# A change to a kernel

A Trainium2 kernel in raw Bass. Each change is traced through the code before it is run; then its result is given, and at the end why.

## The inputs

From the reference program:

~~~python
kernel_name = 'mk_perceiver_d4_seqx_r8_a6d029'
~~~

The reference program's inputs, by name, type and shape:

~~~text
x: float32 [32, 32, 128]
ctx_1024: float32 [32, 257, 128]
fside_Bx16xSxS2_0: float32 [32, 16, 32, 257]
mask_BxS2_bk1: bool [32, 257]
L0_xattn_Wk: float32 [128, 128]
L0_xattn_Wv: float32 [128, 128]
L0_xattn_bv: float32 [128]
L0_xattn_Wq: float32 [128, 128]
L0_xattn_bq: float32 [128]
L0_xattn_Wo: float32 [128, 128]
L0_xattn_bo: float32 [128]
L0_attn_Wq: float32 [128, 128]
L0_attn_Wk: float32 [128, 128]
L0_attn_Wv: float32 [128, 128]
L0_attn_Wg: float32 [128, 128]
L0_attn_Wo: float32 [128, 128]
L0_attn_gamma: float32 [128]
L0_attn_beta: float32 [128]
L0_ffn_Wg: float32 [128, 8]
L0_ffn_Ws1: float32 [128, 256]
L0_ffn_Ws3: float32 [128, 256]
L0_ffn_Ws2: float32 [256, 128]
L0_ffn_We1: float32 [8, 128, 256]
L0_ffn_We3: float32 [8, 128, 256]
L0_ffn_We2: float32 [8, 256, 128]
L1_xattn_Wq: float32 [128, 1024]
L1_xattn_Wkv: float32 [128, 2048]
L1_xattn_Wo: float32 [1024, 128]
L1_xattn_bo: float32 [128]
L1_attn_wq: float32 [128, 128]
L1_attn_wk: float32 [32, 128]
L1_attn_wv: float32 [32, 128]
L1_attn_wo: float32 [128, 128]
L1_ffn_gate_w: float32 [128, 4]
L1_ffn_gate_b: float32 [4]
L1_ffn_dp_w1: float32 [128, 64]
L1_ffn_dp_b1: float32 [64]
L1_ffn_dp_w2: float32 [64, 1]
L1_ffn_dp_b2: float32 [1]
L1_ffn_ew1: float32 [4, 128, 256]
L1_ffn_eb1: float32 [4, 256]
L1_ffn_ew2: float32 [4, 256, 128]
L1_ffn_eb2: float32 [4, 128]
L2_xattn_Wq: float32 [128, 128]
L2_xattn_Wk: float32 [128, 128]
L2_xattn_Wv: float32 [128, 128]
L2_xattn_Wo: float32 [128, 128]
L2_xattn_W1: float32 [512, 128]
L2_xattn_b1: float32 [512]
L2_xattn_W2: float32 [128, 512]
L2_xattn_b2: float32 [128]
L2_xattn_g1: float32 [128]
L2_xattn_be1: float32 [128]
L2_xattn_g2: float32 [128]
L2_xattn_be2: float32 [128]
L2_attn_Wq: float32 [128, 128]
L2_attn_bq: float32 [128]
L2_attn_Wk: float32 [128, 128]
L2_attn_bk: float32 [128]
L2_attn_Wv: float32 [128, 128]
L2_attn_bv: float32 [128]
L2_attn_Wo: float32 [128, 128]
L2_attn_bo: float32 [128]
L2_attn_rel_bias: float32 [32, 16]
L2_attn_W1: float32 [128, 128]
L2_attn_b1: float32 [128]
L2_attn_W2: float32 [128, 128]
L2_attn_b2: float32 [128]
L2_ffn_Wg: float32 [4, 128, 4]
L2_ffn_bg: float32 [4, 4]
L2_ffn_W1: float32 [4, 128, 512]
L2_ffn_b1: float32 [4, 512]
L2_ffn_W2: float32 [4, 512, 128]
L2_ffn_b2: float32 [4, 128]
L3_xattn_Wq: float32 [128, 128]
L3_xattn_bq: float32 [128]
L3_xattn_Wk: float32 [128, 128]
L3_xattn_bk: float32 [128]
L3_xattn_Wv: float32 [128, 128]
L3_xattn_bv: float32 [128]
L3_xattn_Wo: float32 [128, 128]
L3_xattn_bo: float32 [128]
L3_attn_W_qkv: float32 [384, 128]
L3_attn_W_proj: float32 [128, 128]
L3_attn_b_proj: float32 [128]
L3_attn_ln_gamma: float32 [128]
L3_attn_ln_beta: float32 [128]
L3_attn_spatial_centers: float32 [128, 2]
L3_ffn_U1: float32 [128, 32]
L3_ffn_V1: float32 [32, 512]
L3_ffn_b1: float32 [512]
L3_ffn_U2: float32 [512, 32]
L3_ffn_V2: float32 [32, 128]
L3_ffn_b2: float32 [128]
~~~

## The kernel

This version passes the check below. Parts that the changes do not touch are left out, as marked.

~~~python
from contextlib import ExitStack
import concourse.bass as bass
from concourse import mybir
F32 = mybir.dt.float32
I32 = mybir.dt.int32
ALU = mybir.AluOpType
ACT = mybir.ActivationFunctionType
AX = mybir.AxisListType.X
P = 128
B = 32
S = 32
NT = B * S // P
# ... lines 13 to 24 left out
def weight_plan():
    groups = {
        "first": [("ident", 128), ("l0x_q", 128), ("l0x_k", 128), ("l0x_v", 128), ("l0x_o", 128),
                  ("cols", 64)],
# ... lines 29 to 47 left out
SPANS, WTOTAL = weight_plan()
# ... lines 49 to 55 left out
FF_UNITS = {"l0f": (0, 9), "l1f": (9, 4), "l2x": (13, 2), "l2f": (15, 8), "l3f": (23, 2)}
# ... lines 57 to 64 left out
    def up(self, name, k=1):
        self.n[name] = self.n.get(name, 0) + k
        return self.value(name)
# ... lines 68 to 81 left out
def perceiver(nc, ctxT, ctxN, fside, mask, wpack, wrows, l1x_w, units, relb, x_in, out):
    ctx = ExitStack()
    with ctx:
        def sb(name, shape, dt=F32):
            return ctx.enter_context(nc.sbuf_tensor(name, shape, dt))
        W = sb("W", [P, WTOTAL])
# ... lines 88 to 90 left out
        XNT = sb("XNT", [P, TOK])
# ... lines 92 to 95 left out
        ACC = sb("ACC", [P, NT, P])
# ... lines 97 to 102 left out
        SM = sb("SM", [P, 1456])
        AR = sb("AR", [P, 18432])
        MK = sb("MK", [P, 3, B], I32)
        PS = ctx.enter_context(nc.psum_tensor("PS", [P, 8, 512], F32))
        PSF = PS[:, :, :].rearrange("p b n -> p (b n)")
        def w(name):
            a, n = SPANS[name]
            return W[:, a:a + n]
# ... lines 111 to 116 left out
        def col(name, n=1):
            a = SPANS["cols"][0] + COLS[name]
            return W[:, a:a + n]
        def ar(a, n):
            return AR[:, a:a + n]
        ident = w("ident")
        eps_col = SM[:, 504:505]
        z_scale, z_shift = SM[:, 506:507], SM[:, 507:508]
        names = """act_ran dve_ran pool_ran
# ... lines 126 to 132 left out
            l0a_mm l0a_act l0a_gate l0a_qk l0a_ksum
            gate_mm gate_hidden gate_entropy gate_shift gate_act expert_weights
            up_ready act_half h_ready down_ready down_used
            y_w_ready y_w_taken yq_ready yq_taken ys_ready yclip yexp yu_ready yu_taken yt_ready yt_taken
# ... lines 137 to 143 left out
            pair_staged pair_staged_d pair_v pair_q pair_landed pair_out_landed pair_out_pool bias_turned bias_taken_r""".split()
        sig = {n: ctx.enter_context(nc.semaphore(n)) for n in names}
# ... lines 146 to 212 left out
        second = SM[:, 728:736]
# ... lines 214 to 240 left out
        LAYERS_FF = {
            "l0f": (True, ACT.Silu, True), "l1f": (False, ACT.Relu, True),
# ... lines 243 to 245 left out
        def _(sp):
            seen = Tally(sp)
            sp.dma_start(X[:, :, :], x_in).then_inc(sig["x_landed"], 16)
            a, cols = SPANS["group_first"]
            sp.dma_start(W[:, a:a + cols], wpack[:, a:a + cols]).then_inc(sig["w_first"], 16)
            sp.dma_start(c_last, ctxN[:, 2 * P:KEYS, 0:P].rearrange("b j f -> b (j f)"))\
                .then_inc(sig["last_landed"], 16)
            def load_units(layer, trips=1):
# ... lines 254 to 261 left out
                if layer == "l0f":
# ... lines 263 to 300 left out
            load_units("l0f")
# ... lines 302 to 318 left out
            load_units("l1f")
# ... lines 320 to 332 left out
                          lambda i: [x_load(i * 4 + (4 + k), k, True, with_bias) for k in range(4)])
                seen.up("xmax", 8)
                seen.up("xs_ready", 8)
            sp.wait_ge(sig["yu_ready"], seen.up("yu_ready", 0))
            x_loads(True)
            load_units("l2x")
            sp.wait_ge(sig["pair_staged"], 2)
            sp.wait_ge(sig["pair_staged_d"], 1)
            for u in range(1, H, 2):
                sp.dma_start(*to_pairs(u)).then_inc(sig["pair_landed"], 16)
            sp.wait_ge(sig["c_out"], seen.up("c_out", 4))
            for u in range(6, 11):
                sp.dma_start(*to_tokens(u)).then_inc(sig["pair_out_landed"], 16)
            load_units("l2f")
            sp.wait_ge(sig["xmax"], seen.up("xmax", 0))
            sp.wait_ge(sig["xs_ready"], seen.up("xs_ready", 0))
            x_loads(False)
            load_units("l3f")
            for hh, ready in enumerate(("out_a", "out_d")):
                sp.wait_ge(sig[ready], 1)
                sp.dma_start(out[:, 4 * hh:4 * hh + 4, :], X[:, 4 * hh:4 * hh + 4, :]).then_inc(sig["out_landed"], 16)
            sp.wait_ge(sig["out_landed"], 32)
        @block.tensor
        def _(pe):
            seen = Tally(pe)
            bank = lambda k: PS[:, k, :]
            def turn(src, ready="norm"):
                for t in range(NT):
                    if ready == "norm":
                        name = "norm_act" if t < 4 else "norm_ready"
                        pe.wait_ge(sig[name], seen.up(name))
                    elif ready and t % 4 == 0:
                        pe.wait_ge(sig[ready], seen.up(ready))
# ... lines 366 to 371 stand in the diff
            def x_written(hh, k):
                pe.wait_ge(sig[("x_half_a", "x_half_d")[hh]], k)
            def carry(src):
                for hh in range(2):
                    pe.matmul(bank(6 + hh), ident, flat(src)[:, 512 * hh:512 * hh + 512], start=True, stop=False,
                              skip_group_check=True)
            def wide(k, weight, src, fresh=False):
                for hh in range(2):
                    if fresh:
                        half_taken(hh)
                    m = pe.matmul(bank(k + hh), weight, src[:, 512 * hh:512 * hh + 512], start=True, stop=True)
                return m
            def project(src, weight, halves=None):
                for t in range(NT):
                    if halves and t % 4 == 0:
                        halves(t // 4)
                    m = pe.matmul(PS[:, 6 + t // 4, 128 * (t % 4):128 * (t % 4) + 128],
                                  src[:, P * t:P * t + P], weight, start=False, stop=True, skip_group_check=True)
                    if t % 4 == 3:
                        m.then_inc(sig["proj_ready"], 1)
            def ff(layer, src, gates=None, second=False, close=True):
                gated = LAYERS_FF[layer][0]
                u0, nu = FF_UNITS[layer]
                def up(q, hh, first=False):
                    if hh == 0:
                        pe.wait_ge(sig[f"unit_landed{q}"], seen.up(f"unit_landed{q}", 16))
                    for c in range(2):
                        if not first:
                            pe.wait_ge(sig["h_ready"], seen.up("h_ready"))
                        m = pe.matmul(bank(2 * c), WB[:, q, 128 * c:128 * c + 128],
                                      src[:, 512 * hh:512 * hh + 512], start=True, stop=True)
                        if gated:
                            m = pe.matmul(bank(2 * c + 1), WB[:, q, UNIT + 128 * c:UNIT + 128 * c + 128],
                                          src[:, 512 * hh:512 * hh + 512], start=True, stop=True)
                        m.then_inc(sig["up_ready"], 1)
# ... lines 407 to 416 left out
                if not second:
                    half_taken(0)
                if gated and not second:
                    half_taken(1)
                up(0, 0, first=True)
                if not gated and not second:
                    half_taken(1)
                if gates:
                    gates()
                up(0, 1)
                down(0, 0, first=True)
                up(1, 0)
                down(0, 1, first=True)
                def body(i):
                    up(1, 1)
                    down(1, 0)
                    up(0, 0)
                    down(1, 1)
                    up(0, 1)
                    down(0, 0)
                    up(1, 0)
                    down(0, 1)
                trips = (nu - 2) // 2
                if trips > 0:
                    seen.loop(trips, {"unit_landed0": 16, "unit_landed1": 16, "h_ready": 8, "down_used": 4}, body)
                up(1, 1)
                down(1, 0)
                if nu % 2:
                    up(0, 0)
                    down(1, 1)
                    up(0, 1)
                    down(0, 0)
                    pe.wait_ge(sig["h_ready"], seen.up("h_ready", 2))
                    down(0, 1)
                else:
                    pe.wait_ge(sig["h_ready"], seen.up("h_ready", 2))
                    down(1, 1)
                if close:
                    pe.wait_ge(sig["down_used"], seen.up("down_used", 2))
# ... lines 456 to 461 stand in the diff
            wide(4, w("l0x_k"), l0_qt).then_inc(sig["lin_ready"], 1)
            def l0_front(s, q):
                pe.wait_ge(sig[f"ctx_landed{q}"], seen.up(f"ctx_landed{q}", 16))
                pe.wait_ge(sig["l0s_staged"], seen.up("l0s_staged"))
                for j in range(4):
                    m = pe.matmul(PS[32 * j:32 * j + 32, 0, 0:KEYS], l0_qs[q][:, 32 * j:32 * j + 32],
                                  l0_cT[q][:, j, 0:KEYS], start=True, stop=True)
                m.then_inc(sig["l0s_scores"], 1)
            def l0_turn(q):
                pe.wait_ge(sig["l0s_exp"], seen.up("l0s_exp"))
                for c in range(2):
                    m = pe.transpose(PS[:, 1, 128 * c:128 * c + 128], l0_p[q][:, 128 * c:128 * c + 128], ident)
                m = pe.transpose(PS[0:1, 1, 256:384], l0_p[q][:, 256:257], ident)
                m.then_inc(sig["l0s_pt"], 1)
            def l0_values(s, q):
                pe.wait_ge(sig["l0s_pt_taken"], seen.up("l0s_pt_taken"))
                if not (isinstance(s, int) and s == 0):
                    pe.wait_ge(sig["l0s_u_taken"], seen.up("l0s_u_taken"))
                pe.wait_ge(sig[f"ctx_rows_landed{q}"], seen.up(f"ctx_rows_landed{q}", 48))
                for c in range(3):
                    for j in range(4):
                        k = slice(0, P) if c < 2 else slice(0, 1)
                        rows = l0_cn[q][:, j, c, 0:P] if c < 2 else l0_cl[q][0:1, j, 0:P]
                        m = pe.matmul(PS[32 * j:32 * j + 32, 2, 0:P], l0_pt[q][k, c, 32 * j:32 * j + 32], rows,
                                      start=(c == 0), stop=(c == 2), skip_group_check=True)
                m.then_inc(sig["l0s_u"], 1)
            def l0_step(s, q):
                l0_turn(q)
                l0_front(s + 1, 1 - q)
                l0_values(s, q)
            l0_front(0, 0)
            l0_step(0, 0)
            seen.loop(L0X_STEPS // 2 - 1, {"ctx_landed0": 16, "ctx_landed1": 16, "ctx_rows_landed0": 48,
                                           "ctx_rows_landed1": 48} | {k: 2 for k in (
                "l0s_staged", "l0s_exp", "l0s_pt_taken", "l0s_u_taken")},
                      lambda i: (l0_step(i * 2 + 1, 1), l0_step(i * 2 + 2, 0)))
            l0_turn(1)
            l0_values(L0X_STEPS - 1, 1)
            pe.wait_ge(sig["l0s_u_taken"], seen.up("l0s_u_taken"))
            turn(l0_u.rearrange("p (t n) -> p t n", t=NT), None)
            pe.wait_ge(sig["bias_ready"], 1)
            carry(X)
# ... lines 504 to 509 stand in the diff
                if t % 4 == 0:
                    half_taken(t // 4)
                if t in (2, 3):
# ... lines 513 to 519 stand in the diff
            m.then_inc(sig["l0a_ksum"], 1)
            def weight_products(m_out):
                for odd in range(2):
                    r = slice(64 * odd, 64 * odd + 64)
                    for k in range(2):
                        for e in range(4):
                            m = pe.matmul(PS[:, 2 + 2 * odd + k, 128 * e:128 * e + 128],
                                          y_w[r, 2 * m_out, 4 * k + e, :], y_w[r, 2 * m_out + 1, 4 * k + e, :],
                                          start=True, stop=True)
                        m.then_inc(sig["y_w_ready"], 1)
            pe.wait_ge(sig["l1x_w_landed"], 16)
# ... lines 531 to 543 stand in the diff
                if t % 4 == 0:
                    half_taken(t // 4)
# ... lines 546 to 552 stand in the diff
                if j >= 2:
                    pe.wait_ge(sig["yq_taken"], seen.up("yq_taken"))
                elif j == 1 and not (isinstance(c, int) and c < 2):
                    pe.wait_ge(sig["yo_taken"], seen.up("yo_taken"))
                for e in range(4):
                    m = pe.matmul(PS[:, 7 * (j % 2), P * e:P * e + P], y_A[:, y_at(4 * j + e), :],
                                  XNT[:, bass.ds(c * P, P)], start=True, stop=True)
                m.then_inc(sig["yq_ready"], 1)
            def y_s(k, first):
                pe.wait_ge(sig[f"ctx_landed{k}"], seen.up(f"ctx_landed{k}", 48))
                if k == 0:
                    pe.wait_ge(sig["yq_taken"], seen.up("yq_taken", 2))
                if not (first and k == 0):
                    pe.wait_ge(sig["yclip"], seen.up("yclip"))
                rhs = y_Q[:, k, :, :].rearrange("p h n -> p (h n)")
                for c in range(2):
                    m = pe.matmul(bank(1 + c), c_T[k][:, P * c:P * c + P], rhs, start=True, stop=True)
                m.then_inc(sig["ys_ready"], 1)
            def y_l(first):
                if not first:
                    pe.wait_ge(sig["yl_clip"], seen.up("yl_clip"))
                for k in range(4):
                    m = pe.matmul(PS[32 * k:32 * k + 32, 3, :], c_lastT,
                                  y_Q[:, k, :, :].rearrange("p h n -> p (h n)"), start=True, stop=True,
                                  skip_group_check=True)
                m.then_inc(sig["yl_mm"], 1)
            def y_lt():
                pe.wait_ge(sig["yl_copied"], seen.up("yl_copied"))
                for g in range(HG):
                    m = pe.transpose(PS[:, 3, P * g:P * g + P], y_S[:, P * g:P * g + P], ident)
                m.then_inc(sig["yl_turned"], 1)
            def y_t(k):
                pe.wait_ge(sig["yu_taken"], seen.up("yu_taken"))
                if k > 0:
                    pe.wait_ge(sig["yt_taken"], seen.up("yt_taken"))
                for g in range(HG):
                    m = pe.transpose(PS[:, 6, P * g:P * g + P], y_U[:, g, :], ident)
# ... lines 590 to 640 left out
            pe.matmul(bank(6), ident, flat(X)[:, 0:512], start=True, stop=False, skip_group_check=True)
            pe.wait_ge(sig["yo_taken"], seen.up("yo_taken"))
            def second_half(hh):
                if hh:
                    pe.matmul(bank(7), ident, flat(X)[:, 512:1024], start=True, stop=False, skip_group_check=True)
            project(OT, ident, second_half)
            def c_scores(half, query, causal):
                out = lambda b, g: PS[32 * b:32 * b + 32, 4 * half + g, :]
                def hide(g):
                    r = slice(32 * g, 32 * g + 32)
                    for b in range(4):
                        pe.matmul(out(b, g).rearrange("p (m k) -> p m k", k=32), ident[r, r],
                                  w("causal")[r].unsqueeze(1).broadcast_to([32, 16, 32]), start=True, stop=False,
                                  skip_group_check=True)
# ... lines 655 to 660 left out
                for g in range(HG):
# ... lines 662 to 666 left out
                    for tt in range(4):
                        for b in range(4):
                            n = 16 * half + 4 * tt + b
                            m = pe.matmul(out(b, g)[:, P * tt:P * tt + P], query(n)[r], c_kb[r, P * n:P * n + P],
                                          start=not causal, stop=True, skip_group_check=True)
                    m.then_inc(sig["c_scores"], 1)
            def c_values(half, source, weight):
                by_head = weight.rearrange("p (g h d) -> p h g d", g=HG, h=4)
                for i in range(16):
                    for h in range(4):
                        m = pe.matmul(PS[32 * h:32 * h + 32, 6 + half, 32 * i:32 * i + 32]
                                      .rearrange("p (g d) -> p g d", g=HG),
                                      source(16 * half + i), by_head[:, h], start=True, stop=True,
                                      skip_group_check=True)
                m.then_inc(sig["cv_ready"], 1)
            def c_turn(u, to=None):
                pe.wait_ge(sig["c_exp"], seen.up("c_exp"))
                for tt in range(4):
                    m = pe.transpose(PS[:, u if to is None else to, P * tt:P * tt + P], c_p[u][:, P * tt:P * tt + P],
                                     ident)
                m.then_inc(sig["c_turned"], 1)
            def c_pair_bias(half):
                for i in range(16):
                    tt, b = i // 4, i % 4
                    for g in range(HG):
                        at = P * (16 * half + i) + 32 * g
                        pe.matmul(PS[32 * g:32 * g + 32, 2 + half, 32 * i:32 * i + 32], c_vb[:, at:at + 32],
                                  c_rt[:, P * tt + 32 * b:P * tt + 32 * b + 32], start=True, stop=True,
                                  skip_group_check=True)
            def c_weigh(u):
# ... lines 697 to 700 left out
                for i in range(16):
                    tt, b = i // 4, i % 4
                    for v in (u, u + 1):
                        g = v % 4
                        at = P * (16 * half + i) + 32 * g
                        m = pe.matmul(PS[32 * g:32 * g + 32, 4 * half, 32 * i:32 * i + 32], c_vb[:, at:at + 32],
                                      c_pt[v][:, P * tt + 32 * b:P * tt + 32 * b + 32], start=True, stop=True,
                                      skip_group_check=True)
                if u % 4 == 2:
                    m.then_inc(sig["c_values"], 1)
            def c_turn_sums(half):
                pe.wait_ge(sig["c_rec"], seen.up("c_rec"))
                pe.transpose(PS[0:64, 4 * half + 1, 0:P], c_sum[half], ident).then_inc(sig["c_rec_turned"], 1)
            def c_spread(half):
# ... lines 715 to 717 left out
                for tt in range(4):
                    m = pe.matmul(PS[:, 4 * half + 1, P * tt:P * tt + P], c_select[0:64, P * tt:P * tt + P],
                                  c_recT[half][0:64, :], start=True, stop=True, skip_group_check=True)
# ... lines 721 to 723 left out
            def fill(hh, src):
                pe.matmul(bank(6 + hh), ident, flat(src)[:, 512 * hh:512 * hh + 512], start=True, stop=False,
                          skip_group_check=True)
            def project_half(hh, weight):
                for t in range(4 * hh, 4 * hh + 4):
                    m = pe.matmul(PS[:, 6 + hh, P * (t % 4):P * (t % 4) + P], OT[:, P * t:P * t + P], weight,
                                  start=False, stop=True, skip_group_check=True)
                m.then_inc(sig["proj_ready"], 1)
            def self_attention(q, k, v, o, wrote, causal, bias=None):
# ... lines 733 to 736 left out
                    pe.matmul(bank(k), weight, XNT[:, 512 * hh:512 * hh + 512], start=True, stop=True)\
                        .then_inc(sig[name], 1)
                turn(XN)
                half_taken(0)
                one(4, 0, "ck_ready", w(k))
                one(5, 0, "cq_ready", w(q))
                half_taken(1)
                c_scores(0, query, causal)
                one(4, 1, "ck_ready", w(k))
                one(5, 1, "cq_ready", w(q))
                c_turn(0)
                x_written(0, wrote)
                c_values(0, token, w(v))
                c_turn(1)
                x_written(1, wrote)
                c_values(1, token, w(v))
                c_scores(1, query, causal)
                c_turn(2)
                c_weigh(0)
                c_turn(3)
                c_turn(4)
                c_weigh(2)
                c_turn_sums(0)
                c_turn(5)
                c_spread(0)
                c_turn(6, 2)
                if bias:
                    pe.wait_ge(sig["bias_ready"], bias)
                fill(0, X)
                c_weigh(4)
                c_turn(7, 3)
                fill(1, X)
                out_taken(0)
                project_half(0, w(o))
# ... lines 771 to 778 stand in the diff
                value = lambda n: c_v[:, 32 * n:32 * n + 32]
                for tt in range(4):
                    m = pe.transpose(PS[:, 0, P * tt:P * tt + P], r_table[:, P * tt:P * tt + P], ident)
                m.then_inc(sig["bias_turned"], 1)
                for half in range(2):
                    pe.wait_ge(sig["pair_v"], half + 1)
                    c_values(half, value, ident)
                pe.wait_ge(sig["ck_taken_d"], 1)
                pe.wait_ge(sig["bias_taken_r"], 1)
                c_scores(0, query, False)
                pe.wait_ge(sig["ck_taken_p"], 1)
                pe.wait_ge(sig["pair_q"], 1)
                c_scores(1, query, False)
                c_turn(0)
                c_turn(1)
                c_turn(2)
                c_turn(3)
                c_weigh(0)
                c_turn(4)
                c_weigh(2)
                c_pair_bias(0)
                c_turn_sums(0)
                c_turn(5)
                c_spread(0)
                c_turn(6)
                c_weigh(4)
                c_turn(7)
                c_pair_bias(1)
                c_turn_sums(1)
                c_weigh(6)
                c_spread(1)
            kq_waits = {}
            pe.wait_ge(sig["w_l1"], 16)
            self_attention("l1a_q", "l1a_k", "l1a_v", "l1a_o", 3, True)
            turn(XN)
            x_written(0, 4)
            for t in range(NT):
                if t % 4 == 0:
                    half_taken(t // 4)
                m = pe.matmul(PS[:, 6, 4 * t:4 * t + 4], XNT[:, P * t:P * t + P], w("l1f_gate"),
                              start=True, stop=True)
            for hh in range(2):
# ... lines 821 to 833 stand in the diff
                    pe.wait_ge(sig[f"ctx_landed{k}"], seen.up(f"ctx_landed{k}", 32 if biased else 16))
                    if not first:
                        pe.wait_ge(sig["xv_taken"], seen.up("xv_taken"))
                    pe.matmul(PS[:, 0, 0:KEYS], w(kname), c_T[k][:, 0:KEYS], start=True, stop=True)\
                        .then_inc(sig["xk_ready"], 1)
                def x_values(k):
                    pe.wait_ge(sig["xk_taken"], seen.up("xk_taken"))
                    for c in range(2):
                        m = pe.matmul(PS[:, 0, P * c:P * c + P], c_T[k][:, P * c:P * c + P], w(vname),
                                      start=True, stop=True)
                    m.then_inc(sig["xv_ready"], 1)
                def x_score(q, g, first):
                    if not first and biased and g % 2 == 0:
                        pe.wait_ge(sig["xmax"], seen.up("xmax"))
                    if not first and not biased and g < 2:
                        pe.wait_ge(sig["xexp"], seen.up("xexp"))
                    m = pe.matmul(PS[:, 2 + g, 0:KEYS], x_qb[q][:, P * g:P * g + P], x_k[q], start=True, stop=True)
                    if g % 2:
                        m.then_inc(sig["xs_ready"], 1)
                def x_turn(q, pair, last=False):
                    if biased or last or pair:
                        pe.wait_ge(sig["xexp"], seen.up("xexp", 2))
                    for c in range(2):
                        for g in (2 * pair, 2 * pair + 1):
                            m = pe.transpose(PS[:, 6 + pair, 256 * c + P * (g % 2):256 * c + P * (g % 2) + P],
                                             x_p[q][:, g, P * c:P * c + P], ident)
                    m.then_inc(sig["xpt_ready"], 1)
                def x_pv(k, first=False, last=False):
                    q = k % 2
                    if last:
                        pe.wait_ge(sig["xv_taken"], seen.up("xv_taken"))
                    pe.wait_ge(sig["xsum_spread"], seen.up("xsum_spread", 2))
                    pe.wait_ge(sig["xpt_a"], seen.up("xpt_a"))
                    pe.wait_ge(sig["xpt_d"], seen.up("xpt_d"))
                    if not first:
                        pe.wait_ge(sig["xt_ready"], seen.up("xt_ready", 3))
                    for g in range(HG):
                        pe.matmul(PS[32 * g:32 * g + 32, 1, 384:448], sel,
                                  x_m[q][:, g, :, :].rearrange("p a f -> p (a f)"), start=True, stop=True,
                                  skip_group_check=True)
                    for c in range(2):
                        for g in range(HG):
                            m = pe.matmul(PS[32 * g:32 * g + 32, 1, 256:384], x_v[k][:, c, 32 * g:32 * g + 32],
                                          x_pt[:, c, P * g:P * g + P], start=(c == 0), stop=(c == 1),
                                          skip_group_check=True)
# ... lines 879 to 889 left out
                        if not start:
                            x_turn(1 - q, 1)
                        x_score(q, 2, start)
                        x_score(q, 3, start)
                        if not end:
                            x_values((k + 1) % 4)
                        if not start:
                            x_pv((k - 1) % 4, first and k == 1)
                if biased:
                    pe.wait_ge(sig["rows_landed"], 16)
                    for k, name in enumerate(("l2x_g1", "l2x_be1")):
                        pe.transpose(PS[:, 7, P + P * k:2 * P + P * k], row(name), ident)
                pe.matmul(PS[:, 7, 0:32], w(vname), c_lastT, start=True, stop=True).then_inc(sig["vlast_ready"], 1)
                x_keys(0, True)
                x_values(0)
                pe.wait_ge(sig["vlast_taken"], seen.up("vlast_taken"))
                x_four(first=True)
                seen.loop(B // 4 - 2, {f"ctx_landed{k}": 32 if biased else 16 for k in range(4)} |
                          ({"xmax": 8} if biased else {}) |
                          {"xexp": 16, "xsum_spread": 8, "xt_ready": 12} |
                          {k: 4 for k in "xk_taken xv_taken xqb xpt_a xpt_d".split()}, lambda i: x_four())
                x_four(last=True)
                x_turn(1, 0, last=True)
                x_turn(1, 1, last=True)
                x_pv(3, last=True)
                seen.up("xt_ready", 3)
                seen.up("xmax", 2 if biased else 2 * B)
                if bias:
                    pe.wait_ge(sig["bias_ready"], bias)
                carry(src)
                pe.wait_ge(sig["x_out"], seen.up("x_out", B if biased else B + 1))
            pe.wait_ge(sig["w_l2"], 16)
            turn(XN)
# ... lines 923 to 930 stand in the diff
            pe.wait_ge(sig["acc_ready"], 1)
            wide(2, w("l2a_q"), XNT, True).then_inc(sig["lin_ready"], 1)
            wide(4, w("l2a_k"), XNT).then_inc(sig["lin_ready"], 1)
            wide(6, w("l2a_v"), XNT).then_inc(sig["lin_ready"], 1)
            pair_attention()
            pe.wait_ge(sig["c_pt_taken"], 16)
            pe.wait_ge(sig["y_ready"], 1)
# ... lines 938 to 943 stand in the diff
            turn(Z)
            for hh in range(2):
                half_taken(hh)
                pe.matmul(bank(2 + hh), w("l2a_w1"), ZT[:, 512 * hh:512 * hh + 512], start=True, stop=True)\
                    .then_inc(sig["lin_ready"], 1)
            pe.wait_ge(sig["acc_ready"], 2)
            carry(ACC)
            def hidden(hh):
# ... lines 952 to 957 stand in the diff
                turn(XN) if r == 0 else turn(ACC, "down_used")
                src = XNT if r == 0 else ZT
                def gates():
                    for t in range(NT):
                        m = pe.matmul(PS[:, 6, 4 * t:4 * t + 4], src[:, P * t:P * t + P],
                                      w("l2f_gate")[:, 4 * r:4 * r + 4], start=True, stop=True)
                    m.then_inc(sig["gate_mm"], 1)
# ... lines 965 to 975 stand in the diff
                half_taken(hh)
                pe.matmul(bank(2 + hh), w("l3f_u1"), XNT[:, 512 * hh:512 * hh + 512], start=True, stop=True)\
                    .then_inc(sig["lin_ready"], 1)
            hidden(0)
            hidden(1)
            ff("l3f", f_pt, second=True, close=False)
            pe.wait_ge(sig["bias_ready"], 11)
            x_written(0, 6)
            x_written(1, 6)
            carry(X)
            turn(ACC, "down_used")
            project(ZT, w("l3f_v2"), half_taken)
        @block.scalar
        def _(act):
            seen = Tally(act)
            def f(o, i, fn=ACT.Identity, **k):
                return act.activation(o, i, fn, **k)
            def prepare(fn):
                f(SM[:, 592:593], ident[:, 0:1], fn).then_inc(sig["act_ran"], 1)
                act.wait_ge(sig["act_ran"], seen.up("act_ran"))
            def norm(src, dst, eps=eps_col):
                prepare(ACT.Sqrt)
                def root(hh):
                    act.wait_ge(sig["var_ready"], seen.up("var_ready"))
                    f(SD[:, 0, 4 * hh:4 * hh + 4], MV[:, 4 * hh:4 * hh + 4, 1], ACT.Sqrt, bias=eps)\
                        .then_inc(sig["std_ready"], 1)
                    act.wait_ge(sig["std_ready"], seen.up("std_ready"))
                def tile(t):
                    f(dst[:, t, :], src(t), bias=SD[:, 2, t:t + 1], scale=SD[:, 1, t:t + 1])\
                        .then_inc(sig["norm_act"], 1)
                    seen.up("norm_act")
                root(0)
                act.wait_ge(sig["shift_ready"], seen.up("shift_ready"))
# ... lines 1009 to 1023 left out
            def ff(layer, gates=None):
                gated, fn, _ = LAYERS_FF[layer]
                nu = FF_UNITS[layer][1]
                def half(q, hh, landed=False):
                    if gated:
                        for c in range(2):
                            act.wait_ge(sig["up_ready"], seen.up("up_ready"))
                            if not landed:
                                act.wait_ge(sig["h_ready"], seen.up("h_ready"))
                            f(f_s[c], PS[:, 2 * c, :], fn).then_inc(sig["act_half"], 1)
                            act.wait_ge(sig["act_half"], seen.up("act_half"))
                        return
                    for c in range(2):
                        act.wait_ge(sig["up_ready"], seen.up("up_ready"))
                        if c == 0 and not landed:
                            act.wait_ge(sig["down_ready"], seen.up("down_ready"))
                        f(f_h[hh][:, c, :], PS[:, 2 * c, :], fn,
                                 bias=WB[:, q, 3 * UNIT + c:3 * UNIT + c + 1]).then_inc(sig["h_ready"], 1)
                        act.wait_ge(sig["h_ready"], seen.up("h_ready"))
                half(0, 0, True)
                half(0, 1, not gated)
                if gates:
                    gates()
                trips = (nu - 2) // 2
                if trips > 0:
                    def body(i):
                        for q in (1, 0):
                            for hh in range(2):
                                half(q, hh)
                    per = {"up_ready": 8, "act_half": 8, "h_ready": 8} if gated else \
                        {"up_ready": 8, "h_ready": 8, "down_ready": 4}
                    seen.loop(trips, per, body)
                half(1, 0)
                half(1, 1)
                if nu % 2:
                    half(0, 0)
                    half(0, 1)
                if gated:
                    seen.up("h_ready", 2)
                    seen.up("down_ready", 2 * nu)
                else:
                    seen.up("down_ready", 2)
# ... lines 1066 to 1076 left out
                if not (isinstance(s, int) and s < 2):
                    act.wait_ge(sig["l0s_pt"], seen.up("l0s_pt"))
                f(l0_p[q], PS[:, 0, 0:KEYS], ACT.Exp, bias=l0_neg[q], accum_out=l0_sum[q]).then_inc(sig["l0s_exp"], 1)
                act.wait_ge(sig["l0s_exp"], seen.up("l0s_exp"))
            l0_exp(0, 0)
            l0_exp(1, 1)
            seen.loop(L0X_STEPS // 2 - 1, {"l0s_max": 2, "l0s_pt": 2, "l0s_exp": 2},
                   lambda i: (l0_exp(None, 0), l0_exp(None, 1)))
            seen.up("l0s_pt", 2)
            turned(l0_ut)
            act.wait_ge(sig["lin_ready"], seen.up("lin_ready"))
            f(l0_ct, PSF[:, 2048:3072], bias=col("l0x_bv")).then_inc(sig["lin_taken"], 1)
            act.wait_ge(sig["lin_taken"], seen.up("lin_taken"))
            norm(carried_tile, XN)
            turned(XNT[:, :], ACT.Exp, True)
            le = ar(2048, 2048).rearrange("p (t n) -> p t n", t=NT)
            lvg = ar(4096, 2048).rearrange("p (c t n) -> p t c n", c=2, t=NT)
            for hh in range(2):
                t4 = slice(4 * hh, 4 * hh + 4)
                b4 = slice(4 - 4 * hh, 8 - 4 * hh)
                act.wait_ge(sig["l0a_mm"], seen.up("l0a_mm", 4))
                f(le[:, t4, :], PS[:, b4, 0:256], ACT.Exp).then_inc(sig["act_ran"], 1)
                act.wait_ge(sig["act_ran"], seen.up("act_ran"))
                act.copy(lvg[:, t4], PS[:, b4, 256:512].rearrange("p t (c n) -> p t c n", c=2))\
                    .then_inc(sig["l0a_act"], 1)
                act.wait_ge(sig["l0a_act"], seen.up("l0a_act"))
            f(ar(5120, 1024), ar(5120, 1024), ACT.Silu).then_inc(sig["l0a_gate"], 1)
            act.wait_ge(sig["l0a_gate"], seen.up("l0a_gate"))
            def weight_products(m_out):
                dst, scale = ((y_A, float(DH1) ** -0.5), (y_M, 1.0))[m_out]
                for k in range(4):
                    act.wait_ge(sig["y_w_ready"], seen.up("y_w_ready"))
                    f(dst[:, 4 * k:4 * k + 4, :], PS[:, 2 + k, :].rearrange("p (h n) -> p h n", h=4),
# ... lines 1110 to 1118 stand in the diff
            f(g_e, PS[:, 6, 0:64], ACT.Sigmoid).then_inc(sig["gate_act"], 1)
            act.wait_ge(sig["gate_act"], seen.up("gate_act"))
            ff("l0f")
            norm(tile_of(X), XN)
            turned(XNT[:, :], ACT.Exp)
            def y_q(j, first):
                act.wait_ge(sig["yq_ready"], seen.up("yq_ready"))
                if j == 0 and not first:
                    act.wait_ge(sig["ys_ready"], seen.up("ys_ready", 4))
                act.copy(y_Q[:, :, 4 * j:4 * j + 4, :],
                         PS[:, 7 * (j % 2), :].rearrange("p (h b n) -> p b h n", h=4, b=4))\
                             .then_inc(sig["yq_taken"], 1)
                act.wait_ge(sig["yq_taken"], seen.up("yq_taken"))
            def y_exp(k, first):
                q = k % 2
                act.wait_ge(sig["yclip"], seen.up("yclip"))
                if not (first and k < 2):
                    act.wait_ge(sig["yu_ready"], seen.up("yu_ready"))
                f(y_P[q], y_C, ACT.Exp).then_inc(sig["yexp"], 1)
                act.wait_ge(sig["yexp"], seen.up("yexp"))
            def y_last_copy():
                act.wait_ge(sig["yl_mm"], seen.up("yl_mm"))
                act.copy(y_S, PS[:, 3, :]).then_inc(sig["yl_copied"], 1)
                act.wait_ge(sig["yl_copied"], seen.up("yl_copied"))
            def y_last_exp(first):
                act.wait_ge(sig["yl_clip"], seen.up("yl_clip"))
                if not first:
                    act.wait_ge(sig["yl_ready"], seen.up("yl_ready", 4))
                f(y_pl, y_lc, ACT.Exp).then_inc(sig["yl_exp"], 1)
                act.wait_ge(sig["yl_exp"], seen.up("yl_exp"))
            def y_t(k, first):
                act.wait_ge(sig["yt_ready"], seen.up("yt_ready"))
                if k == 0 and not first:
# ... lines 1152 to 1211 left out
            def self_attention(scale, second_norm=False):
                norm(carried_tile, XN)
                turned(XNT[:, :])
                if second_norm:
                    act.wait_ge(sig["second_var"], 1)
                    f(second, second, ACT.Sqrt, bias=eps_col).then_inc(sig["second_std"], 1)
# ... lines 1218 to 1264 left out
            ff("l1f")
# ... lines 1266 to 1305 left out
            ff("l2x")
# ... lines 1307 to 1317 left out
            for u in range(0, H, 2):
                act.dma_start(*to_pairs(u)).then_inc(sig["pair_landed"], 16)
# ... lines 1320 to 1322 left out
            act.wait_ge(sig["pair_landed"], 16 * H)
# ... lines 1324 to 1357 left out
            for r in range(4):
                turned(XNT[:, :] if r == 0 else ZT[:, :], LAYERS_FF["l2f"][1])
                ff("l2f", gate_exp)
# ... lines 1361 to 1370 left out
            ff("l3f")
# ... lines 1372 to 1376 left out
        def _(dve):
# ... lines 1378 to 1467 left out
            def ff(layer, into=ACC, middle=None):
                gated, _, weighed = LAYERS_FF[layer]
# ... lines 1470 to 1510 left out
                else:
# ... lines 1512 to 1522 left out
                    elif layer == "l1f":
# ... lines 1524 to 1592 left out
            for hh in range(2):
# ... lines 1594 to 1596 left out
                dve.wait_ge(sig["l0a_act"], seen.up("l0a_act"))
# ... lines 1598 to 1600 left out
                dve.scalar_tensor_tensor(out=ar(0, 2048)[:, s], in0=ar(2048, 2048)[:, s], scalar=1.0,
                                         in1=ar(0, 2048)[:, s], op0=ALU.min, op1=ALU.add).then_inc(sig["l0a_qk"], 1)
                dve.wait_ge(sig["l0a_qk"], seen.up("l0a_qk"))
# ... lines 1604 to 1652 left out
            ff("l0f", into=X)
# ... lines 1654 to 1807 left out
            ff("l1f", into=X, middle=lambda: expert_biases(X))
# ... lines 1809 to 1905 left out
            ff("l2x")
# ... lines 1907 to 1926 left out
            dve.wait_ge(sig["pair_landed"], 16 * H)
# ... lines 1928 to 1962 left out
            for r in range(4):
# ... lines 1964 to 1979 left out
                ff("l2f", into, middle=lambda: expert_biases(into))
# ... lines 1981 to 1986 left out
            tt(second, MV[:, :, 1], SD[:, 1, :], ALU.mult).then_inc(sig["dve_ran"], 1)
            dve.wait_ge(sig["dve_ran"], seen.up("dve_ran"))
            tt(second, second, SD[:, 1, :], ALU.mult).then_inc(sig["second_var"], 1)
# ... lines 1990 to 1992 left out
            dve.reciprocal(second, second).then_inc(sig["second_root"], 1)
# ... lines 1994 to 2002 left out
            ff("l3f")
# ... lines 2004 to 2008 left out
        def _(pool):
            seen = Tally(pool)
            for g in ("l0", "l1", "l2", "l3"):
                a, cols = SPANS["group_" + g]
# ... lines 2013 to 2019 left out
                pool.dma_start(W[:, a:a + cols], wpack[:, a:a + cols]).then_inc(sig["w_" + g], 16)
# ... lines 2021 to 2092 left out
            def spread_values():
                for tt in range(4):
                    pool.tensor_copy(c_select[0:64, P * tt:P * tt + P].rearrange("p (g h d) -> p g h d", g=HG, h=4),
                                     ident[0:64, 0:64].rearrange("p (g t h) -> p g t h", g=HG, t=4)[:, :, tt]
# ... lines 2097 to 2183 left out
            pool.wait_ge(sig["pair_landed"], 16 * H)
# ... lines 2185 to 2214 left out
            pool.tensor_tensor(Z[:, :, :], XN[:, :, :], second.unsqueeze(2).broadcast_to([P, NT, P]), ALU.mult)\
# ... lines 2216 to 2231 left out
def kernel(**inputs):
# ... lines 2233 to 2243 left out
    put("ident", np.eye(P, dtype=f))
# ... lines 2245 to 2286 left out
    def put_col(name, v):
        at = SPANS["cols"][0] + COLS[name]
# ... lines 2289 to 2328 left out
    u0 = FF_UNITS["l0f"][0]
# ... lines 2330 to 2332 left out
    for e in range(4):
        unit(FF_UNITS["l1f"][0] + e, a["L1_ffn_ew1"][e], None, a["L1_ffn_eb1"][e], a["L1_ffn_ew2"][e])
# ... lines 2335 to 2376 left out
~~~

## The check

Each version is built for the chip and then run in the instruction-level simulator with its race detector on. The run must end, and the outputs must be finite and agree with the reference within bounds. A version can fail by a data race, a semaphore race, a deadlock, NaN or inf, wrong values, a read of memory that it has not written, or a refusal by the build. The simulator fills memory that was never written with NaN and refuses most reads of bytes that still belong to an earlier tile.

## Change 1, to the kernel above

~~~diff
--- before.py
+++ after.py
@@ -366,6 +366,9 @@
                     m = pe.transpose(PS[:, t // 4, 128 * (t % 4):128 * (t % 4) + 128], src[:, t, :], ident)
                     if t % 4 == 3:
                         m.then_inc(sig["turned"], 1)
+            def keep_clock(k, times, cols=512):
+                for _ in range(times):
+                    pe.matmul(PS[:, k, 0:cols], ident, W[:, 0:cols], start=True, stop=True, skip_group_check=True)
             def half_taken(hh):
                 name = ("turned_a", "turned_d")[hh]
                 pe.wait_ge(sig[name], seen.up(name))
@@ -456,6 +459,7 @@
             pe.wait_ge(sig["w_first"], 16)
             pe.wait_ge(sig["last_landed"], 16)
             pe.transpose(PS[:, 7, 0:32], c_last, ident[0:32, 0:32]).then_inc(sig["last_turned"], 1)
+            keep_clock(2, 3, 256)
             turn(XN)
             wide(2, w("l0x_q"), XNT, True).then_inc(sig["lin_ready"], 1)
             pe.wait_ge(sig["lin_taken"], seen.up("lin_taken"))
@@ -504,6 +508,7 @@
             wide(4, w("l0x_v"), l0_ut, True).then_inc(sig["lin_ready"], 1)
             pe.wait_ge(sig["lin_taken"], seen.up("lin_taken"))
             project(l0_ct, w("l0x_o"))
+            keep_clock(2, 2)
             pe.wait_ge(sig["w_l0"], 16)
             turn(XN)
             for t in range(NT):
@@ -513,7 +518,10 @@
                     x_written(t - 2, 1)
                 m = pe.matmul(bank((t + 4) % 8), XNT[:, P * t:P * t + P], w("l0a_qkvg"), start=True, stop=True)
                 m.then_inc(sig["l0a_mm"], 1)
-            pe.wait_ge(sig["l0a_qk"], seen.up("l0a_qk", 2))
+            pe.wait_ge(sig["l0a_act"], 1)
+            pe.wait_ge(sig["l0a_qk"], seen.up("l0a_qk"))
+            keep_clock(4, 3)
+            pe.wait_ge(sig["l0a_qk"], seen.up("l0a_qk"))
             lk = ar(0, 2048).rearrange("p (t n) -> p t n", t=NT)
             for hh in range(2):
                 m = pe.matmul(bank(hh), w("blockones"), lk[:, 4 * hh:4 * hh + 4, 128:256], start=True, stop=True)
@@ -531,13 +539,14 @@
             pe.wait_ge(sig["l0a_act"], 2)
             weight_products(0)
             carry(X)
+            pe.wait_ge(sig["y_w_taken"], seen.up("y_w_taken", 4))
+            weight_products(1)
             turn(Z, "stream_ready")
             seen.up("norm_act", 4)
             seen.up("norm_ready", 4)
             project(ZT, w("l0a_o"), half_taken)
             pe.wait_ge(sig["y_w_taken"], seen.up("y_w_taken", 4))
-            weight_products(1)
-            pe.wait_ge(sig["y_w_taken"], seen.up("y_w_taken", 4))
+            keep_clock(2, 2)
             turn(XN)
             x_written(0, 2)
             for t in range(NT):
@@ -546,7 +555,8 @@
                 m = pe.matmul(PS[:, 6, 8 * t:8 * t + 8], XNT[:, P * t:P * t + P], w("l0f_gate"),
                               start=True, stop=True)
             m.then_inc(sig["gate_mm"], 1)
-            ff("l0f", XNT, second=True)
+            ff("l0f", XNT, lambda: keep_clock(5, 5), second=True)
+            keep_clock(2, 2)
             turn(XN)
             half_taken(0)
             def y_q(c, j):
@@ -771,8 +781,10 @@
                 c_turn_sums(1)
                 c_weigh(6)
                 c_spread(1)
+                keep_clock(2, 1, 256)
                 out_taken(1)
                 project_half(1, w(o))
+                keep_clock(2, 1)
             def pair_attention():
                 kq_waits.update(ck_taken=(0,), cq_taken=(), cq_taken_d=())
                 query = lambda n: c_q[:, 32 * n:32 * n + 32]
@@ -780,6 +792,8 @@
                 for tt in range(4):
                     m = pe.transpose(PS[:, 0, P * tt:P * tt + P], r_table[:, P * tt:P * tt + P], ident)
                 m.then_inc(sig["bias_turned"], 1)
+                pe.wait_ge(sig["pair_landed"], 16 * 10)
+                keep_clock(1, 4)
                 for half in range(2):
                     pe.wait_ge(sig["pair_v"], half + 1)
                     c_values(half, value, ident)
@@ -821,13 +835,15 @@
                 m = pe.matmul(PS[0:64, 2 + hh, :], w("l1f_dp1"), XNT[:, 512 * hh:512 * hh + 512],
                               start=True, stop=True)
             m.then_inc(sig["gate_mm"], 1)
+            keep_clock(4, 1)
             pe.wait_ge(sig["gate_hidden"], seen.up("gate_hidden"))
             x_written(1, 4)
             for t in range(NT):
                 m = pe.matmul(PS[:, 7, t:t + 1], g_h[0:64, P * t:P * t + P], w("l1f_dp2")[0:64, :],
                               start=True, stop=True)
             m.then_inc(sig["gate_mm"], 1)
-            ff("l1f", XNT, second=True)
+            ff("l1f", XNT, lambda: keep_clock(5, 3), second=True)
+            keep_clock(2, 2)
             def cross(kname, vname, biased, src, bias=None):
                 sel = w("head_mask")[:, 0:32]
                 def x_keys(k, first=False):
@@ -923,8 +939,10 @@
             wide(2, w("l2x_q"), XNT, True).then_inc(sig["xq_mm"], 1)
             cross("l2x_k", "l2x_v", True, XN)
             project(OT, w("l2x_o"))
+            keep_clock(2, 1)
             turn(Z)
             ff("l2x", ZT)
+            keep_clock(2, 9)
             seen.up("norm_act", 4)
             seen.up("norm_ready", 4)
             turn(XN)
@@ -938,6 +956,7 @@
             carry(ACC)
             out_taken(0)
             out_taken(1)
+            keep_clock(2, 8)
             pe.wait_ge(sig["pair_out_landed"], 16 * 11)
             pe.wait_ge(sig["pair_out_pool"], 16 * (H - 11))
             project(ZT, w("l2a_o"))
@@ -952,6 +971,7 @@
                 name = ("lin_taken", "lin_taken_d")[hh]
                 pe.wait_ge(sig[name], seen.up(name))
             project(OT, w("l2a_w2"), hidden)
+            keep_clock(4, 6)
             seen.up("norm_act", 4)
             seen.up("norm_ready", 4)
             def moe_round(r):
@@ -965,11 +985,13 @@
                 ff("l2f", src, gates, close=r == 3)
             for r in range(4):
                 moe_round(r)
+            keep_clock(2, 2)
             pe.wait_ge(sig["w_l3"], 16)
             turn(XN)
             wide(2, w("l3x_q"), XNT, True).then_inc(sig["xq_mm"], 1)
             cross("l3x_k", "l3x_v", False, X, 9)
             project(OT, w("l3x_o"))
+            keep_clock(2, 1)
             self_attention("l3a_q", "l3a_k", "l3a_v", "l3a_o", 5, False, 10)
             turn(XN)
             for hh in range(2):
@@ -1110,9 +1132,9 @@
                       scale=scale).then_inc(sig["y_w_taken"], 1)
                     act.wait_ge(sig["y_w_taken"], seen.up("y_w_taken"))
             weight_products(0)
+            weight_products(1)
             norm(lambda t: ar(4096 + P * t, P), Z)
             turned(ZT[:, :])
-            weight_products(1)
             norm(carried_tile, XN)
             turned(XNT[:, :], ACT.Sigmoid, True)
             act.wait_ge(sig["gate_mm"], seen.up("gate_mm"))
~~~

### Trace

1. The hunks in order.
 - `keep_clock(k, times, cols)` is new: matmuls `ident` x `W[:, 0:cols]` into bank k, with no increment.
 - Start: bank 2, 3 times, 256 columns, before `turn(XN)`.
 - After `project(l0_ct, ...)`: bank 2, twice.
 - l0a: the wait of 2 on `l0a_qk` becomes `l0a_act >= 1`, one `l0a_qk`, bank 4 three times, one more `l0a_qk`.
 - `weight_products(1)` moves ahead of `turn(Z)` on PE and ahead of the Z norm on ACT; bank 2 twice later.
 - l0f and l1f: bank 5 as the `gates` callback, bank 2 after; bank 4 once in the l1f gate.
 - `self_attention`: bank 2 before `out_taken(1)` and after `project_half(1)`.
 - `pair_attention`: a wait `pair_landed >= 160`, then bank 1 four times.
 - l2x, l2a, l2f, l3x: bank 2 or 4 in six places.

2. Operands. `ident` and `W` are fp32 SBUF; 512 fp32 columns are one 2 KiB bank, the matmul limit. Could `W[:, 0:512]` be unwritten or be overwritten later? `groups` lists "first" first, with 5*128 + 64 = 704 columns, and PE waits `w_first` 16 before the first call. The span arithmetic is left out, but the listing order puts it at column 0. Later groups load `W[:, a:a + cols], wpack[:, a:a + cols]`, the same columns in W and in wpack, so two groups with different data cannot share columns. The reads are of constant bytes.

3. `start=True` clears the written-bits of the named bank only. Banks 6 and 7, which hold the open residual sums from `carry` and `fill`, are never named by a `keep_clock`, so no open sum there loses its bits.

4. Start and l0x. Bank 2 has no earlier reader at the first call; `wide(2, ...)` follows on the same engine. In the second, the earlier readers of bank 2 are covered by `lin_taken` after `wide(2, ...)` and by the last `l0s_u_taken` wait before `turn(l0_u...)`.

5. l0a. t = 0..3 write banks 4..7, t = 4..7 write banks 0..3. ACT for hh = 0 reads `PS[:, 4:8, ...]` twice, and the second read increments `l0a_act` to 1. DVE increments `l0a_qk` for hh = 0 on the op that consumes `ar(0, 2048)`. Can DVE still be reading bank 4? Its PSUM reads are in omitted lines; the printed consumer of their result for that half carries the increment. The two single waits add up to the removed wait of 2, so the tally is kept before `l0a_ksum`. `l0a_act` has one producer, ACT, in order, so `>= 1` names one increment.

6. `weight_products` order. PE: four `y_w_ready`, carry, wait `y_w_taken` 4, four more, Z turn, project, wait 8. ACT: takes 4, takes 4, then norms Z. ACT needs `y_w_ready` 8, which PE issues after `y_w_taken` 4; no cycle. Banks 2..5 are rewritten only after 4 takes. `bank(2)` is then filled by `keep_clock` only after 8. Where `y_M` lies is left out; whether its earlier write lands on bytes in use cannot be decided here.

7. Feed-forward callbacks. `ff` calls `gates()` after `up(0, 0)`, before the first `down`. Bank 5 in l0f was last read by ACT's take of `weight_products`, awaited (8). In l1f it held `c_spread(1)` (bank 4*1+1 = 5), consumed for the half that `out_taken(1)` precedes. After each `ff`, bank 2 was an `up` output; the closing `h_ready` wait of 2 covers the last up outputs. Bank 4 in the l1f gate held the half 1 values, behind the same `out_taken(1)`.

8. `self_attention`. `c_turn(6, 2)` writes bank 2, and something copies it into `c_pt[6]`. Is the copy over before `keep_clock(2, 1, 256)`? `c_weigh(6)` reads `c_pt[6]` and `c_pt[7]` as matmul operands earlier in PE order; its waits are left out, but it must have the copy to be right, so the bank is free.

9. `pair_attention`, bank 1. The last reader was the turn's second half, taken before `wide(2, w("l2a_q"), XNT, True)` through `half_taken(1)`. The bank is free.

10. The wait `pe.wait_ge(sig["pair_landed"], 16 * 10)`. Who increments? SP: `for u in range(1, H, 2): sp.dma_start(*to_pairs(u)).then_inc(sig["pair_landed"], 16)`. ACT: `for u in range(0, H, 2): act.dma_start(...)`, same semaphore. H: `pair_out_landed` is awaited at 16 * 11 and `pair_out_pool` at 16 * (H - 11), and HG = 4 groups of 4 heads give 16. So eight DMAs on each queue, total 256.

11. Which increments meet 160? 8 from ACT and 2 from SP do; so do 2 from ACT and 8 from SP, or partial counts of all sixteen. The Trainium skill's DMA engines page says each DMA's participating engines post their +1 independently, that an intermediate value does not tell which bytes landed, and that DMAs in flight sharing one semaphore can fill each other's count. Nothing printed orders the SP transfers against the ACT ones.

12. Does another printed wait have this form? ACT, DVE and Pool all wait `16 * H`, the full total, met only by every increment. `out_landed` is awaited at 32 of 32, and `pair_out_landed` at 16 * 11, the full count that its name and the Pool share suggest. The new wait alone stops part way among unordered increments from two queues. That no data is read after it (only `ident` and `W`) closes a data race, not the ambiguity of the wait.

13. Deadlock there? Staging depends on the three `wide` calls issued earlier, and 256 exceeds 160, so the wait ends.

14. Remaining places. After l2x `project`, bank 2 held scores, whose exp was awaited by `x_turn`. Before `project(ZT, w("l2a_o"))`, bank 2 held `c_pair_bias(0)`; `out_taken(0)` and `out_taken(1)` come first, but their bodies and the reader are left out, so this stays undecided. After `l2a_w2`, bank 4 held pair scores and values, long consumed. After l2f, `close=r == 3` awaits `down_used`. l3x repeats the l2x pattern.

15. Weighing. The partial wait on `pair_landed` is present on every schedule and fits a wait that different increments can meet; the undecided `y_M` placement and the bank 2 reader before l2a_o are only possible. The forecast is a semaphore race report at PE's wait for 160, with some chance that the detector tolerates it because nothing depends on it.

Verdict before the run: it fails with a semaphore race (chance of passing: 30 in 100).

### Result

The version failed with a semaphore race.

~~~text
SemaphoreRace: PE (I-3019) waits for semaphore $243 pair_landed >= 160, which can be met by SP (I-365) (incremented it to 16), Activation (I-6541) (incremented it to 32), SP (I-366) (incremented it to 48), Activation (I-6542) (incremented it to 64), SP (I-367) (incremented it to 80), Activation (I-6543) (incremented it to 96), SP (I-368) (incremented it to 112), Activation (I-6544) (incremented it to 128), SP (I-369) (incremented it to 144), Activation (I-6545) (incremented it to 160) and also by Activation (I-6543) (incremented it to 96), SP (I-368) (incremented it to 112), Activation (I-6544) (incremented it to 128), SP (I-369) (incremented it to 144), Activation (I-6545) (incremented it to 160), SP (I-370) (incremented it to 176), Activation (I-6546) (incremented it to 192), SP (I-371) (incremented it to 208), Activation (I-6547) (incremented it to 224), SP (I-372) (incremented it to 
~~~

## Trying a fix

Step 11, with 10 and 12, found this: PE (I-3019) waits for 160 on `pair_landed`, where SP and Activation increments mix up to 224 before the message is cut. The repair needs the full total, `16 * H`, which no subset meets; no other printed wait has the slip.

~~~diff
--- before.py
+++ after.py
@@ -793,5 +793,5 @@
                     m = pe.transpose(PS[:, 0, P * tt:P * tt + P], r_table[:, P * tt:P * tt + P], ident)
                 m.then_inc(sig["bias_turned"], 1)
-                pe.wait_ge(sig["pair_landed"], 16 * 10)
+                pe.wait_ge(sig["pair_landed"], 16 * H)
                 keep_clock(1, 4)
                 for half in range(2):
~~~

Only all sixteen DMAs can reach 256, so the wait names one set of increments. ACT, DVE and Pool already wait for that total, and PE issues the `wide` products and `bias_turned` first, so a cycle is unlikely. The clock matmuls stay. The remaining risk is a fault hidden behind the first: the left-out reader of bank 2 before `l2a_o`, or the place of `y_M`. Both look less likely than a pass. Chance of passing: 83 in 100.

The patched version passed the check.

The run confirms that the patched version passes the check, though it was not run on a chip. The patch cures the fault: 16 * H needs every transfer. The four bank 1 matmuls can no longer run while some of the transfers are still in flight, since they now wait for all of them. The forecast's doubts about bank 2 and `y_M` rest on left-out lines; the check raised nothing there.

## Why change 1 failed

The message lists two different sets of increments that meet the wait for 160. An increment that a wait for at least a count did not count is safe when it is ordered after the wait, or after the increments that were counted. Here no printed line orders the remaining transfers after either. Before the change no printed wait on `pair_landed` stopped part way; Activation, DVE and Pool wait for `16 * H`.

A chip would likely take no harm (not run): the matmuls behind the wait read only `ident` and `W` and write the free bank 1.

The trace in hindsight. The forecast was right. Steps 10 to 12 decided it, and they hold.

Step 13 rested on left-out lines about staging, and H = 16 in step 10 was inferred; the message shows an eighth SP transfer, SP (I-372), which fits. The doubts left open in step 6, where `y_M` lies, and step 14, the reader of bank 2 before `project(ZT, w("l2a_o"))`, concern code that the patch leaves as it was. The check found no fault there, but the lines that would explain why are left out.

To carry over. When a change adds a wait for a count below the full total of a semaphore, check that every increment it does not count is ordered after the wait or after the increments it counts. Transfers in flight together, on two queues or on one, do not give that order by themselves, and the check reports the race even if nothing after the wait reads their data.
